# A change to a kernel

A Trainium2 kernel in raw Bass. Each change is traced through the code before it is run; then its result is given, and at the end why.

## The inputs

From the reference program:

~~~python
kernel_name = 'mk_adj_preln_d2_adj_r2_54a78e'
~~~

The reference program's inputs, by name, type and shape:

~~~text
x: float32 [8, 1024, 256]
adj: float32 [8, 1024, 1024]
L0_gnn_W: float32 [256, 512]
L1_gnn_W1: float32 [512, 256]
L1_gnn_b1: float32 [512]
L1_gnn_gamma: float32 [512]
L1_gnn_beta: float32 [512]
L1_gnn_W2: float32 [256, 512]
L1_gnn_b2: float32 [256]
~~~

## The kernel

This version passes the check below. Parts that the changes do not touch are left out, as marked.

~~~python
from contextlib import ExitStack
import concourse.bass as bass
from concourse import mybir
from concourse.alu_op_type import AluOpType as ALU
F32 = mybir.dt.float32
F32R = mybir.dt.float32r
ACT = mybir.ActivationFunctionType
P = 128
ACC_BANKS = 6
TP_BANKS = 2
SLOTS = 4
X_PARTS = 4
T_LAG = 3
EARLY = 4
DEG_EPS = 1e-6
LN_EPS = 1e-5
TINY = 1.1754944e-38
DMA = 16
def acc_order(NT, chunks, FT):
    order = [("Z", i) for i in range(NT)] + [("A", i) for i in range(NT)] + [("C1", i) for i in range(NT)]
    order += [("C2", c * FT + f) for c in range(chunks) for f in range(FT)]
    for i in range(NT + T_LAG + 1):
        if i < NT:
            order.append(("W1", i))
        if i > T_LAG:
            order.append(("W2", i - T_LAG - 1))
    order += [("C3", i) for i in range(NT)] + [("C4", i) for i in range(NT)]
    return {key: n for n, key in enumerate(order)}
def build(nc, x, adj, adj_t, w0, w1, w2, b1, b2, gamma, beta, ident, out):
    B, N, _ = adj.shape
    F = x.shape[2]
    D = w1.shape[2]
    NT = N // P
    FT = F // P
    DT = D // P
    CH = N // 512
    FP = F + 2
    NUM = acc_order(NT, CH, FT)
    PER = len(NUM)
    TPS = 2 * NT
    assert PER % ACC_BANKS == 0 and TPS % TP_BANKS == 0 and NT % SLOTS == 0 and D == 512
    with ExitStack() as ctx:
        def sb(name, shape, dt=F32):
            return ctx.enter_context(nc.sbuf_tensor(name, shape, dt))
        def sem(name):
            return ctx.enter_context(nc.semaphore(name))
        adj_in = sb("adj_in", [P, SLOTS, N])
        adjT_in = sb("adjT_in", [P, SLOTS, NT, P])
        H = sb("H", [P, NT, N], F32R)
        HT = sb("HT", [P, NT, N], F32R)
        x_sb = sb("x_sb", [P, NT, F])
        s_sb = sb("s_sb", [P, NT, F])
        fbuf = sb("fbuf", [P, NT * F])
        zb = sb("zb", [P, NT, F + 1])
        v_hi = sb("v_hi", [P, NT, FP], F32R)
        v_lo = sb("v_lo", [P, NT, F], F32R)
        g_hi = sb("g_hi", [P, NT, F], F32R)
        g_lo = sb("g_lo", [P, NT, F], F32R)
        w0_sb = sb("w0_sb", [P, FT, 2 * F])
        w1_sb = sb("w1_sb", [P, FT, D])
        w2_sb = sb("w2_sb", [P, DT, F])
# ... lines 62 to 67 left out
        h0 = sb("h0", [P, 3, F])
        u_sb = sb("u_sb", [P, 2, F])
        h_sb = sb("h_sb", [P, 2, F])
        v1_sb = sb("v1_sb", [P, D])
        t_sb = sb("t_sb", [P, T_LAG + 1, D])
        hnT = sb("hnT", [P, 2, DT, P])
        neg_half = sb("neg_half", [P, 1])
# ... lines 75 to 85 left out
        nmr = sb("nmr", [P, 2, NT])
        deg = sb("deg", [P, NT])
        deg_inv = sb("deg_inv", [P, NT])
        cnt = sb("cnt", [P, NT])
        b_inv = sb("b_inv", [P, NT])
        d_sum = sb("d_sum", [P, NT])
        d_pos = sb("d_pos", [P, NT])
        d_safe = sb("d_safe", [P, NT])
        d_rec = sb("d_rec", [P, NT])
        d_inv = sb("d_inv", [P, NT])
# ... lines 96 to 98 left out
        acc_banks = [ctx.enter_context(nc.psum_tensor(f"acc{k}", [P, 512], F32)) for k in range(ACC_BANKS)]
        tp_banks = [ctx.enter_context(nc.psum_tensor(f"tp{k}", [P, 512], F32)) for k in range(TP_BANKS)]
        def acc(key, i):
            return acc_banks[NUM[key, i] % ACC_BANKS]
# ... lines 103 to 111 left out
        acc_full = sem("acc_full")
        acc_drained = sem("acc_drained")
        tp_full = sem("tp_full")
        tp_drained = sem("tp_drained")
        ones_set = sem("ones_set")
# ... lines 117 to 139 left out
        h_split = sem("h_split")
        s_biased = sem("s_biased")
        s_ready = sem("s_ready")
        adjT_used = sem("adjT_used")
        cnt_guarded = sem("cnt_guarded")
        b_ready = sem("b_ready")
        g_hi_ready = sem("g_hi_ready")
        t_ready = sem("t_ready")
        t_stats = sem("t_stats")
        t_moments = sem("t_moments")
        t_ve = sem("t_ve")
        t_rstd = sem("t_rstd")
        n_ready = sem("n_ready")
        y_hi_ready = sem("y_hi_ready")
        def tile(b, i):
            return b * NT + (i + 1)
        def full(b, key, i):
            return b * PER + (NUM[key, i] + 1)
        def drained(b, key, i):
            return b * PER + (NUM[key, i] + 1 + ACC_BANKS)
        def bank_free(b, key, i):
            return b * PER + (NUM[key, i] + 1)
        def hn_group(b, i):
            return b * TPS + (NT + i)
        def h0_group(b, i):
            return b * TPS + i
        def loaded(b, i):
            return b * (DMA * NT // SLOTS) + DMA * (i // SLOTS + 1)
        block = ctx.enter_context(nc.Block())
        @block.sync
        def _(sp):
            def load_adj(b, i):
                sp.dma_start(adj_in[:, i % SLOTS, :], adj[b, i * P:(i + 1) * P, :]).then_inc(adj_loaded[i % SLOTS], DMA)
            def load_adjT(b, i):
                sp.dma_start(adjT_in[:, i % SLOTS, :, :], adj_t[b, i]).then_inc(adjT_loaded[i % SLOTS], DMA)
            def load_x(b):
                w = NT // X_PARTS
                for k in range(X_PARTS):
                    part = x[b, k * w * P:(k + 1) * w * P, :].rearrange("(i p) f -> p i f", p=P)
                    sp.dma_start(x_sb[:, k * w:(k + 1) * w, :], part).then_inc(x_loaded[k], DMA)
            def load_wrow(b):
                sp.dma_start(wrow[:, :], adj[b, 0:1, :].to_broadcast([P, N])).then_inc(wrow_loaded, DMA)
# ... lines 182 to 189 left out
            def graph(b, more):
                for i in range(SLOTS, NT):
                    sp.wait_ge(adj_used, tile(b, i - SLOTS))
                    load_adj(b, i)
                for i in range(SLOTS, NT):
                    sp.wait_ge(adjT_used, tile(b, i - SLOTS))
                    load_adjT(b, i)
                if more:
                    for i in range(SLOTS):
                        sp.wait_ge(adj_used, tile(b, NT - SLOTS + i))
                        load_adj(b + 1, i)
                    load_wrow(b + 1)
                    for i in range(SLOTS):
                        sp.wait_ge(adjT_used, tile(b, NT - SLOTS + i))
                        load_adjT(b + 1, i)
                    sp.wait_ge(x1_ready, tile(b, NT - 1))
                    load_x(b + 1)
                for i in range(NT):
                    sp.wait_ge(acc_drained, drained(b, "C4", i))
                    sp.dma_start(out[b, i * P:(i + 1) * P, :], s_sb[:, i, :]).then_inc(out_stored, DMA)
            with sp.Fori(0, B - 1) as b:
                graph(b, True)
            graph(B - 1, False)
            sp.wait_ge(out_stored, DMA * (B * NT + 1))
        @block.tensor
        def _(pe):
            def take_bank(b, key, i):
                pe.wait_ge(acc_drained, bank_free(b, key, i))
            def transpose_h0(b, i):
                g = h0_group(b, i)
                pe.wait_ge(tp_drained, g + 1)
                pe.wait_ge(h0_ready, tile(b, i))
                for f in range(FT):
                    last = nc.tensor.transpose(tp_banks[i % TP_BANKS][:, f * P:(f + 1) * P],
                                               h0[:, i % 3, f * P:(f + 1) * P], ident_sb[:, :])
                last.then_inc(tp_full, 1)
            def product_H(ps, lhs, hi, lo, k, done=False):
                nc.tensor.matmul(ps, lhs, hi, start=(k == 0), stop=False)
                last = nc.tensor.matmul(ps, lhs, lo, start=False, stop=(k == NT - 1))
                if k == NT - 1:
                    last.then_inc(acc_full, 1)
            def c1_step(b, e, k):
                ps = acc("C1", e)
                lhs = H[:, k, e * P:(e + 1) * P]
                nc.tensor.matmul(ps[:, 0:FP], lhs, v_hi[:, k, :], start=(k == 0), stop=False)
                last = nc.tensor.matmul(ps[:, 0:F], lhs, v_lo[:, k, :], start=False, stop=(k == NT - 1))
                if k == NT - 1:
                    last.then_inc(acc_full, 1)
            def c3_step(e, k):
                product_H(acc("C3", e)[:, 0:F], H[:, k, e * P:(e + 1) * P], v_hi[:, k, 0:F], v_lo[:, k, :], k)
            def c4_step(i, k):
                product_H(acc("C4", i)[:, 0:F], HT[:, k, i * P:(i + 1) * P], g_hi[:, k, :], g_lo[:, k, :], k)
            def graph(b, more):
                for i in range(NT):
                    take_bank(b, "Z", i)
                    pe.wait_ge(tp_drained, h0_group(b, i) + 1 + TP_BANKS)
                    for f in range(FT):
                        last = nc.tensor.matmul(acc("Z", i)[:, :], h0T[:, i, f, :], w0_sb[:, f, :],
# ... lines 248 to 251 left out
                for i in range(NT):
                    take_bank(b, "A", i)
                    pe.wait_ge(adjT_loaded[i % SLOTS], loaded(b, i))
                    for k in range(NT):
                        if i == 0:
                            pe.wait_ge(acc_drained, drained(b, "Z", k))
                        last = nc.tensor.matmul(acc("A", i)[:, 0:F + 1], adjT_in[:, i % SLOTS, k, :], zb[:, k, :],
                                                start=(k == 0), stop=(k == NT - 1))
                    last.then_inc(acc_full, 1)
                pe.wait_ge(H_set, tile(b, NT - 1))
                first = ACC_BANKS
                for e in range(first):
                    take_bank(b, "C1", e)
                    for k in range(NT - 2):
                        if e == 0:
                            pe.wait_ge(h_split, tile(b, k))
                        c1_step(b, e, k)
                for e in range(first):
                    for k in (NT - 2, NT - 1):
                        if e == 0:
                            pe.wait_ge(h_split, tile(b, k))
                        c1_step(b, e, k)
                for e in range(first, NT):
                    take_bank(b, "C1", e)
                    for k in range(NT):
                        c1_step(b, e, k)
                pe.wait_ge(adjT_used, tile(b, NT - 1))
                for c in range(CH):
                    for f in range(FT):
                        n = c * FT + f
                        take_bank(b, "C2", n)
                        for k in range(NT):
                            if n == 0:
                                pe.wait_ge(acc_drained, drained(b, "C1", k))
                            rhs = HT[:, k, c * 512:(c + 1) * 512]
                            nc.tensor.matmul(acc("C2", n)[:, :], g_hi[:, k, f * P:(f + 1) * P], rhs,
                                             start=(k == 0), stop=False)
                            last = nc.tensor.matmul(acc("C2", n)[:, :], g_lo[:, k, f * P:(f + 1) * P], rhs,
                                                    start=False, stop=(k == NT - 1))
                        last.then_inc(acc_full, 1)
                pe.wait_ge(w12_loaded, 2 * DMA)
                for i in range(NT + T_LAG + 1):
                    if i < NT:
# ... lines 295 to 308 left out
                    if i > T_LAG:
                        j = i - T_LAG - 1
                        take_bank(b, "W2", j)
                        pe.wait_ge(tp_drained, hn_group(b, j) + 1 + TP_BANKS)
                        for d in range(DT):
                            last = nc.tensor.matmul(acc("W2", j)[:, 0:F], hnT[:, j % 2, d, :], w2_sb[:, d, :],
                                                    start=(d == 0), stop=(d == DT - 1))
                        last.then_inc(acc_full, 1)
                for e in (0, 1):
                    take_bank(b, "C3", e)
                    for k in range(NT - 1):
                        if e == 0:
                            pe.wait_ge(acc_drained, drained(b, "W2", k))
                        c3_step(e, k)
                pe.wait_ge(acc_drained, drained(b, "W2", NT - 1))
                for e in (0, 1):
                    c3_step(e, NT - 1)
                for e in range(2, NT):
                    take_bank(b, "C3", e)
                    for k in range(NT):
                        c3_step(e, k)
                    if more and e >= 4:
                        transpose_h0(b + 1, e - 4)
                for i in (0, 1):
                    take_bank(b, "C4", i)
                    for k in range(NT - 1):
                        if i == 0:
                            pe.wait_ge(acc_drained, drained(b, "C3", k))
                        c4_step(i, k)
                pe.wait_ge(acc_drained, drained(b, "C3", NT - 1))
                for i in (0, 1):
                    c4_step(i, NT - 1)
                for i in range(2, NT):
                    take_bank(b, "C4", i)
                    for k in range(NT):
                        c4_step(i, k)
            pe.wait_ge(ident_loaded, DMA)
            for i in range(EARLY):
                transpose_h0(0, i)
            pe.wait_ge(w0_loaded, DMA)
            pe.wait_ge(ones_set, 3)
            with pe.Fori(0, B - 1) as b:
                graph(b, True)
            graph(B - 1, False)
        @block.scalar
        def _(act):
            def make_h0(b, i):
                act.wait_ge(x_ln, tile(b, i))
                if i >= 3:
                    act.wait_ge(tp_full, h0_group(b, i - 3) + 1)
                nc.scalar.activation(h0[:, i % 3, :], x_sb[:, i, :], ACT.Relu, bias=nmr[:, 0, i:i + 1],
                                     scale=rstd[:, 0, i:i + 1]).then_inc(h0_ready, 1)
            def take_h0T(b, i):
                act.wait_ge(tp_full, h0_group(b, i) + 1)
                nc.scalar.activation(h0T[:, i, :, :], tp_banks[i % TP_BANKS][:, 0:F], ACT.Copy).then_inc(tp_drained, 1)
            def graph(b, more):
                for i in range(NT):
                    act.wait_ge(acc_full, full(b, "Z", i))
                    nc.scalar.activation(za[:, i, :], acc("Z", i)[:, 0:F], ACT.Copy).then_inc(za_ready, 1)
                    if i < NT - EARLY:
                        take_h0T(b, EARLY + i)
                        if i + 1 < NT - EARLY:
                            make_h0(b, EARLY + i + 1)
                for i in range(NT):
                    act.wait_ge(x1_ln, tile(b, i))
                    if i >= 2:
                        act.wait_ge(h_split, tile(b, i - 2))
                        act.wait_ge(s_ready, tile(b, i - 2))
                    nc.scalar.activation(h_sb[:, i % 2, :], s_sb[:, i, :], ACT.Relu, bias=nmr[:, 1, i:i + 1],
                                         scale=rstd[:, 1, i:i + 1])
                    nc.scalar.activation(v_hi[:, i, 0:F], s_sb[:, i, :], ACT.Relu, bias=nmr[:, 1, i:i + 1],
                                         scale=rstd[:, 1, i:i + 1]).then_inc(h_ready, 1)
                for e in range(NT):
                    act.wait_ge(b_ready, tile(b, e))
                    nc.scalar.activation(g_hi[:, e, :], acc("C1", e)[:, 0:F], ACT.Copy,
                                         scale=b_inv[:, e:e + 1]).then_inc(g_hi_ready, 1)
                act.wait_ge(rows_loaded, 4 * DMA)
                for i in range(T_LAG, NT + T_LAG + 1):
                    if i < NT + T_LAG:
                        j = i - T_LAG
                        act.wait_ge(tp_full, hn_group(b, j) + 1)
                        for d in range(DT):
                            last = nc.scalar.activation(hnT[:, j % 2, d, :], tp_banks[j % TP_BANKS][:, d * P:(d + 1) * P],
                                                        ACT.Identity, bias=beta_sb[:, d:d + 1],
                                                        scale=gamma_sb[:, d:d + 1])
                        last.then_inc(tp_drained, 1)
                    if i > T_LAG:
                        j = i - T_LAG - 1
                        act.wait_ge(acc_full, full(b, "W2", j))
                        nc.scalar.activation(v_hi[:, j, 0:F], acc("W2", j)[:, 0:F], ACT.Copy).then_inc(y_hi_ready, 1)
                for e in range(NT):
                    act.wait_ge(acc_full, full(b, "C3", e))
                    nc.scalar.activation(g_hi[:, e, :], acc("C3", e)[:, 0:F], ACT.Copy,
                                         scale=b_inv[:, e:e + 1]).then_inc(g_hi_ready, 1)
                    if more:
                        if 1 <= e <= EARLY + 1:
                            make_h0(b + 1, e - 1)
                        if e >= NT - EARLY:
                            take_h0T(b + 1, e - (NT - EARLY))
            act.sem_inc(tp_drained, TP_BANKS)
            for i in range(EARLY + 1):
                make_h0(0, i)
                if i >= 1:
                    take_h0T(0, i - 1)
            for i in range(1, SLOTS):
                act.dma_start(adjT_in[:, i, :, :], adj_t[0, i]).then_inc(adjT_loaded[i], DMA)
            for dst, src in ((b1_sb, b1), (b2_sb, b2), (gamma_sb, gamma), (beta_sb, beta)):
                act.dma_start(dst[:, :], src).then_inc(rows_loaded, DMA)
# ... lines 417 to 422 left out
        def _(pool):
            def inverse_std(b, i, ln, mv, moments, ve_sem, rstd_sem):
                pool.wait_ge(moments, tile(b, i))
                if ln < 2:
                    nc.gpsimd.tensor_tensor(neg_mean[:, ln, i:i + 1], zero[:, :], mv[:, i, 0:1], ALU.subtract)
                nc.gpsimd.tensor_tensor(ve[:, ln, i:i + 1], mv[:, i, 1:2], eps[:, :], ALU.add).then_inc(ve_sem, 1)
                pool.wait_ge(ve_sem, tile(b, i))
                nc.gpsimd.tensor_tensor(rstd[:, ln, i:i + 1], ve[:, ln, i:i + 1], neg_half[:, :],
                                        ALU.pow).then_inc(rstd_sem, 1)
            def shift(b, i, ln, rstd_sem, ln_sem):
                pool.wait_ge(rstd_sem, tile(b, i))
                nc.gpsimd.tensor_tensor(nmr[:, ln, i:i + 1], neg_mean[:, ln, i:i + 1], rstd[:, ln, i:i + 1],
                                        ALU.mult).then_inc(ln_sem, 1)
            def ln_x(b, i):
                inverse_std(b, i, 0, x_mv, x_moments, x_ve, x_rstd)
                shift(b, i, 0, x_rstd, x_ln)
            def residual(b, i):
                pool.wait_ge(h_ready, tile(b, i))
                nc.gpsimd.tensor_tensor(s_sb[:, i, :], s_sb[:, i, :], b2_sb[:, :], ALU.add).then_inc(s_biased, 1)
                pool.wait_ge(s_biased, tile(b, i))
                nc.gpsimd.tensor_tensor(s_sb[:, i, :], s_sb[:, i, :], h_sb[:, i % 2, :], ALU.add).then_inc(s_ready, 1)
            def graph(b, more):
                for i in range(NT):
                    inverse_std(b, i, 1, x1_mv, x1_moments, x1_ve, x1_rstd)
                    shift(b, i, 1, x1_rstd, x1_ln)
                    if i >= 1:
                        residual(b, i - 1)
                residual(b, NT - 1)
                for i in range(NT + T_LAG + 1):
                    if i < NT:
                        inverse_std(b, i, 2, t_mv, t_moments, t_ve, t_rstd)
                    if more and i > T_LAG:
                        ln_x(b + 1, i - T_LAG - 1)
            nc.gpsimd.memset(zero[:, :], 0.0).then_inc(consts_set, 1)
            nc.gpsimd.memset(eps[:, :], LN_EPS).then_inc(consts_set, 1)
            nc.gpsimd.memset(neg_half[:, :], -0.5).then_inc(consts_set, 1)
            pool.wait_ge(consts_set, 3)
            for i in range(NT):
                ln_x(0, i)
# ... lines 462 to 466 left out
        def _(dve):
            def stats_x(b, i):
                dve.wait_ge(x_loaded[i * X_PARTS // NT], b * DMA + DMA)
                nc.vector.bn_stats(x_st[:, i, :], x_sb[:, i, :]).then_inc(x_stats, 1)
            def moments_x(i):
                nc.vector.bn_aggr(x_mv[:, i, :], x_st[:, i, :]).then_inc(x_moments, 1)
            def mask_rows(b, i):
                dve.wait_ge(adj_loaded[i % SLOTS], loaded(b, i))
                if i == 0:
                    dve.wait_ge(wrow_loaded, b * DMA + DMA)
                slot = adj_in[:, i % SLOTS, :]
                nc.vector.tensor_scalar(H[:, i, :], slot, 0.0, None, ALU.not_equal).then_inc(H_set, 1)
                dve.wait_ge(H_set, tile(b, i))
                nc.vector.scalar_tensor_tensor(out=slot, in0=slot, scalar=0.0, in1=wrow[:, :], op0=ALU.not_equal,
                                               op1=ALU.mult, accum_out=d_sum[:, i:i + 1]).then_inc(adj_used, 1)
            def invert_d(b):
                dve.wait_ge(adj_used, tile(b, NT - 1))
                nc.vector.tensor_scalar(d_pos[:, :], d_sum[:, :], 0.0, None, ALU.is_gt).then_inc(d_positive, 1)
                nc.vector.tensor_scalar(d_safe[:, :], d_sum[:, :], TINY, None, ALU.max).then_inc(d_guarded, 1)
                dve.wait_ge(d_guarded, b + 1)
                nc.vector.reciprocal(d_rec[:, :], d_safe[:, :]).then_inc(d_divided, 1)
                dve.wait_ge(d_divided, b + 1)
                nc.vector.tensor_tensor(d_inv[:, :], d_rec[:, :], d_pos[:, :], ALU.mult).then_inc(d_ready, 1)
            def split_h(b, i):
                dve.wait_ge(h_ready, tile(b, i))
                nc.vector.tensor_tensor(v_lo[:, i, :], h_sb[:, i % 2, :], v_hi[:, i, 0:F].bitcast(F32),
                                        ALU.subtract).then_inc(h_split, 1)
            def guard_count(b, e):
                dve.wait_ge(acc_full, full(b, "C1", e))
                nc.vector.tensor_scalar(cnt[:, e:e + 1], acc("C1", e)[:, F:F + 1], 1.0, None,
                                        ALU.max).then_inc(cnt_guarded, 1)
            def invert_count(b, e):
                dve.wait_ge(cnt_guarded, tile(b, e))
                nc.vector.reciprocal(b_inv[:, e:e + 1], cnt[:, e:e + 1]).then_inc(b_ready, 1)
            def split_g(key, e, parts):
                dve.wait_ge(g_hi_ready, parts)
                nc.vector.scalar_tensor_tensor(out=g_lo[:, e, :], in0=acc(key, e)[:, 0:F], scalar=b_inv[:, e:e + 1],
                                               in1=g_hi[:, e, :].bitcast(F32), op0=ALU.mult,
                                               op1=ALU.subtract).then_inc(acc_drained, 1)
            def graph(b, more):
                for i in range(NT):
                    dve.wait_ge(acc_full, full(b, "Z", i))
                    dve.wait_ge(za_ready, tile(b, i))
                    nc.vector.tensor_copy(zb[:, i, 0:F], acc("Z", i)[:, F:2 * F]).then_inc(acc_drained, 1)
                    if i % 2 == 0:
                        mask_rows(b, NT // 2 + i // 2)
                invert_d(b)
                for i in range(NT):
# ... lines 515 to 526 left out
                    nc.vector.scalar_tensor_tensor(out=s_sb[:, i, :], in0=u_sb[:, i % 2, :], scalar=0.0,
                                                   in1=x_sb[:, i, :], op0=ALU.max, op1=ALU.add).then_inc(x1_ready, 1)
                    dve.wait_ge(x1_ready, tile(b, i))
                    nc.vector.bn_stats(x1_st[:, i, :], s_sb[:, i, :]).then_inc(x1_stats, 1)
                    dve.wait_ge(ones_set, 3)
                    dve.wait_ge(x1_stats, tile(b, i))
                    nc.vector.bn_aggr(x1_mv[:, i, :], x1_st[:, i, :]).then_inc(x1_moments, 1)
                    if i >= 1:
                        split_h(b, i - 1)
                    dve.wait_ge(adjT_loaded[i % SLOTS], loaded(b, i))
                    nc.vector.tensor_scalar(HT[:, :, i * P:(i + 1) * P], adjT_in[:, i % SLOTS, :, :], 0.0, None,
                                            ALU.not_equal).then_inc(adjT_used, 1)
                split_h(b, NT - 1)
                guard_count(b, 0)
                invert_count(b, 0)
                for e in range(NT):
                    ahead = e + 1 < ACC_BANKS
                    if ahead:
                        guard_count(b, e + 1)
                    if e >= ACC_BANKS:
                        guard_count(b, e)
                        invert_count(b, e)
                    dve.wait_ge(b_ready, tile(b, e))
                    split_g("C1", e, b * (2 * NT) + (e + 1))
                    if ahead:
                        invert_count(b, e + 1)
                for c in range(CH):
                    for f in range(FT):
                        n = c * FT + f
                        dve.wait_ge(acc_full, full(b, "C2", n))
                        nc.vector.tensor_copy(uT[:, f, c * 512:(c + 1) * 512], acc("C2", n)[:, :]).then_inc(acc_drained, 1)
                dve.wait_ge(rows_loaded, 4 * DMA)
                dve.wait_ge(d_ready, b + 1)
                for i in range(NT + T_LAG + 1):
# ... lines 561 to 570 left out
                    if i < NT:
                        dve.wait_ge(acc_drained, drained(b, "W1", i))
                        if i > T_LAG:
                            dve.wait_ge(tp_full, hn_group(b, i - T_LAG - 1) + 1)
                        nc.vector.tensor_scalar(t_sb[:, i % (T_LAG + 1), :], v1_sb[:, :], 0.0, None, ALU.max).then_inc(t_ready, 1)
                        dve.wait_ge(t_ready, tile(b, i))
                        nc.vector.bn_stats(t_st[:, i, :], t_sb[:, i % (T_LAG + 1), :]).then_inc(t_stats, 1)
                        dve.wait_ge(ones_set, 3)
                        dve.wait_ge(t_stats, tile(b, i))
                        nc.vector.bn_aggr(t_mv[:, i, :], t_st[:, i, :]).then_inc(t_moments, 1)
                    if i > T_LAG:
                        j = i - T_LAG - 1
                        if more:
                            stats_x(b + 1, j)
                            dve.wait_ge(x_stats, tile(b + 1, j))
                        dve.wait_ge(y_hi_ready, tile(b, j))
                        nc.vector.tensor_tensor(v_lo[:, j, :], acc("W2", j)[:, 0:F], v_hi[:, j, 0:F].bitcast(F32),
                                                ALU.subtract).then_inc(acc_drained, 1)
                        if more:
                            moments_x(j)
                for e in range(NT):
                    split_g("C3", e, b * (2 * NT) + (NT + e + 1))
                for i in range(NT):
                    dve.wait_ge(acc_full, full(b, "C4", i))
                    dve.wait_ge(s_ready, tile(b, i))
                    nc.vector.scalar_tensor_tensor(out=s_sb[:, i, :], in0=acc("C4", i)[:, 0:F], scalar=d_inv[:, i:i + 1],
                                                   in1=s_sb[:, i, :], op0=ALU.mult, op1=ALU.add).then_inc(acc_drained, 1)
                    if more and i % 2 == 0:
                        mask_rows(b + 1, i // 2)
            nc.vector.memset(zb[:, :, F:F + 1], 1.0).then_inc(ones_set, 1)
            nc.vector.memset(v_hi[:, :, F:F + 1].bitcast(F32), 1.0).then_inc(ones_set, 1)
            nc.vector.memset(v_hi[:, :, F + 1:F + 2].bitcast(F32), 0.0).then_inc(ones_set, 1)
            dve.sem_inc(acc_drained, ACC_BANKS)
            for i in range(NT):
                stats_x(0, i)
# ... lines 606 to 612 left out
def kernel(x, adj, L0_gnn_W, L1_gnn_W1, L1_gnn_b1, L1_gnn_gamma, L1_gnn_beta, L1_gnn_W2, L1_gnn_b2):
# ... lines 614 to 617 left out
    B, N, _ = adj.shape
    F = x.shape[2]
    NT = N // P
    def rows_on_partitions(a):
        a = np.asarray(a)
        return np.ascontiguousarray(a.reshape(-1, P, a.shape[1]).transpose(1, 0, 2))
    def spread(v):
        return np.ascontiguousarray(np.broadcast_to(np.asarray(v), (P, len(v))))
    def per_partition(v):
        return np.ascontiguousarray(np.asarray(v).reshape(-1, P).T)
    W = np.asarray(L0_gnn_W)
# ... lines 629 to 642 left out
    args = [nc.dram_tensor(f"in_{k}", a.shape, mybir.dt.from_np(a.dtype), kind="ExternalInput").ap()
            for k, a in arrays.items()]
    out = nc.dram_tensor("out", x.shape, F32, kind="ExternalOutput").ap()
# ... lines 646 to 649 left out
~~~

## The check

Each version is built for the chip and then run in the instruction-level simulator with its race detector on. The run must end, and the outputs must be finite and agree with the reference within bounds. A version can fail by a data race, a semaphore race, a deadlock, NaN or inf, wrong values, a read of memory that it has not written, or a refusal by the build. The simulator fills memory that was never written with NaN and refuses most reads of bytes that still belong to an earlier tile.

## Change 1, to the kernel above

~~~diff
--- before.py
+++ after.py
@@ -11,6 +11,7 @@
 SLOTS = 4
 X_PARTS = 4
 T_LAG = 3
+FIRST = 5
 EARLY = 4
 DEG_EPS = 1e-6
 LN_EPS = 1e-5
@@ -34,7 +35,6 @@
     FT = F // P
     DT = D // P
     CH = N // 512
-    FP = F + 2
     NUM = acc_order(NT, CH, FT)
     PER = len(NUM)
     TPS = 2 * NT
@@ -52,10 +52,8 @@
         s_sb = sb("s_sb", [P, NT, F])
         fbuf = sb("fbuf", [P, NT * F])
         zb = sb("zb", [P, NT, F + 1])
-        v_hi = sb("v_hi", [P, NT, FP], F32R)
-        v_lo = sb("v_lo", [P, NT, F], F32R)
-        g_hi = sb("g_hi", [P, NT, F], F32R)
-        g_lo = sb("g_lo", [P, NT, F], F32R)
+        v_sb = sb("v_sb", [P, NT, 2, F], F32R)
+        g_sb = sb("g_sb", [P, NT, 2, F], F32R)
         w0_sb = sb("w0_sb", [P, FT, 2 * F])
         w1_sb = sb("w1_sb", [P, FT, D])
         w2_sb = sb("w2_sb", [P, DT, F])
@@ -68,6 +66,8 @@
         h0 = sb("h0", [P, 3, F])
         u_sb = sb("u_sb", [P, 2, F])
         h_sb = sb("h_sb", [P, 2, F])
+        low_sb = sb("low_sb", [P, 2, F])
+        sum_sb = sb("sum_sb", [P, 2, F])
         v1_sb = sb("v1_sb", [P, D])
         t_sb = sb("t_sb", [P, T_LAG + 1, D])
         hnT = sb("hnT", [P, 2, DT, P])
@@ -86,6 +86,8 @@
         nmr = sb("nmr", [P, 2, NT])
         deg = sb("deg", [P, NT])
         deg_inv = sb("deg_inv", [P, NT])
+        cnt_half = sb("cnt_half", [P, 2, NT])
+        cnt_sum = sb("cnt_sum", [P, NT])
         cnt = sb("cnt", [P, NT])
         b_inv = sb("b_inv", [P, NT])
         d_sum = sb("d_sum", [P, NT])
@@ -141,9 +143,15 @@
         s_biased = sem("s_biased")
         s_ready = sem("s_ready")
         adjT_used = sem("adjT_used")
+        half_counted = sem("half_counted")
+        rest_counted = sem("rest_counted")
+        cnt_summed = sem("cnt_summed")
         cnt_guarded = sem("cnt_guarded")
         b_ready = sem("b_ready")
+        low_scaled = sem("low_scaled")
         g_hi_ready = sem("g_hi_ready")
+        g_ready = sem("g_ready")
+        out_ready = sem("out_ready")
         t_ready = sem("t_ready")
         t_stats = sem("t_stats")
         t_moments = sem("t_moments")
@@ -163,6 +171,11 @@
             return b * TPS + (NT + i)
         def h0_group(b, i):
             return b * TPS + i
+        def g_tile(b, key, e):
+            return b * (2 * NT) + ((NT if key == "C3" else 0) + e + 1)
+        def low_tile(b, key, i):
+            return b * (3 * NT) + ({"C1": 0, "C3": NT, "C4": 2 * NT}[key] + i + 1)
+        COUNTS = NT + NT // 2
         def loaded(b, i):
             return b * (DMA * NT // SLOTS) + DMA * (i // SLOTS + 1)
         block = ctx.enter_context(nc.Block())
@@ -205,7 +218,7 @@
                     sp.wait_ge(x1_ready, tile(b, NT - 1))
                     load_x(b + 1)
                 for i in range(NT):
-                    sp.wait_ge(acc_drained, drained(b, "C4", i))
+                    sp.wait_ge(out_ready, tile(b, i))
                     sp.dma_start(out[b, i * P:(i + 1) * P, :], s_sb[:, i, :]).then_inc(out_stored, DMA)
             with sp.Fori(0, B - 1) as b:
                 graph(b, True)
@@ -223,22 +236,24 @@
                     last = nc.tensor.transpose(tp_banks[i % TP_BANKS][:, f * P:(f + 1) * P],
                                                h0[:, i % 3, f * P:(f + 1) * P], ident_sb[:, :])
                 last.then_inc(tp_full, 1)
-            def product_H(ps, lhs, hi, lo, k, done=False):
-                nc.tensor.matmul(ps, lhs, hi, start=(k == 0), stop=False)
-                last = nc.tensor.matmul(ps, lhs, lo, start=False, stop=(k == NT - 1))
+            def step(key, t, k):
+                lhs, rhs = (HT, g_sb) if key == "C4" else (H, v_sb)
+                last = nc.tensor.matmul(acc(key, t)[:, :], lhs[:, k, t * P:(t + 1) * P], rhs[:, k, :, :],
+                                        start=(k == 0), stop=(k == NT - 1))
                 if k == NT - 1:
                     last.then_inc(acc_full, 1)
-            def c1_step(b, e, k):
-                ps = acc("C1", e)
-                lhs = H[:, k, e * P:(e + 1) * P]
-                nc.tensor.matmul(ps[:, 0:FP], lhs, v_hi[:, k, :], start=(k == 0), stop=False)
-                last = nc.tensor.matmul(ps[:, 0:F], lhs, v_lo[:, k, :], start=False, stop=(k == NT - 1))
-                if k == NT - 1:
-                    last.then_inc(acc_full, 1)
-            def c3_step(e, k):
-                product_H(acc("C3", e)[:, 0:F], H[:, k, e * P:(e + 1) * P], v_hi[:, k, 0:F], v_lo[:, k, :], k)
-            def c4_step(i, k):
-                product_H(acc("C4", i)[:, 0:F], HT[:, k, i * P:(i + 1) * P], g_hi[:, k, :], g_lo[:, k, :], k)
+            def first_tiles(b, key, tiles, early, sem_, count):
+                for t in range(tiles):
+                    take_bank(b, key, t)
+                    for k in range(early):
+                        if t == 0:
+                            pe.wait_ge(sem_, count(k))
+                        step(key, t, k)
+                for t in range(tiles):
+                    for k in range(early, NT):
+                        if t == 0:
+                            pe.wait_ge(sem_, count(k))
+                        step(key, t, k)
             def graph(b, more):
                 for i in range(NT):
                     take_bank(b, "Z", i)
@@ -259,22 +274,11 @@
                                                 start=(k == 0), stop=(k == NT - 1))
                     last.then_inc(acc_full, 1)
                 pe.wait_ge(H_set, tile(b, NT - 1))
-                first = ACC_BANKS
-                for e in range(first):
-                    take_bank(b, "C1", e)
-                    for k in range(NT - 2):
-                        if e == 0:
-                            pe.wait_ge(h_split, tile(b, k))
-                        c1_step(b, e, k)
-                for e in range(first):
-                    for k in (NT - 2, NT - 1):
-                        if e == 0:
-                            pe.wait_ge(h_split, tile(b, k))
-                        c1_step(b, e, k)
-                for e in range(first, NT):
+                first_tiles(b, "C1", FIRST, NT - 2, h_split, lambda k: tile(b, k))
+                for e in range(FIRST, NT):
                     take_bank(b, "C1", e)
                     for k in range(NT):
-                        c1_step(b, e, k)
+                        step("C1", e, k)
                 pe.wait_ge(adjT_used, tile(b, NT - 1))
                 for c in range(CH):
                     for f in range(FT):
@@ -282,11 +286,11 @@
                         take_bank(b, "C2", n)
                         for k in range(NT):
                             if n == 0:
-                                pe.wait_ge(acc_drained, drained(b, "C1", k))
+                                pe.wait_ge(g_ready, g_tile(b, "C1", k))
                             rhs = HT[:, k, c * 512:(c + 1) * 512]
-                            nc.tensor.matmul(acc("C2", n)[:, :], g_hi[:, k, f * P:(f + 1) * P], rhs,
+                            nc.tensor.matmul(acc("C2", n)[:, :], g_sb[:, k, 0, f * P:(f + 1) * P], rhs,
                                              start=(k == 0), stop=False)
-                            last = nc.tensor.matmul(acc("C2", n)[:, :], g_lo[:, k, f * P:(f + 1) * P], rhs,
+                            last = nc.tensor.matmul(acc("C2", n)[:, :], g_sb[:, k, 1, f * P:(f + 1) * P], rhs,
                                                     start=False, stop=(k == NT - 1))
                         last.then_inc(acc_full, 1)
                 pe.wait_ge(w12_loaded, 2 * DMA)
@@ -314,39 +318,23 @@
                             last = nc.tensor.matmul(acc("W2", j)[:, 0:F], hnT[:, j % 2, d, :], w2_sb[:, d, :],
                                                     start=(d == 0), stop=(d == DT - 1))
                         last.then_inc(acc_full, 1)
-                for e in (0, 1):
-                    take_bank(b, "C3", e)
-                    for k in range(NT - 1):
-                        if e == 0:
-                            pe.wait_ge(acc_drained, drained(b, "W2", k))
-                        c3_step(e, k)
-                pe.wait_ge(acc_drained, drained(b, "W2", NT - 1))
-                for e in (0, 1):
-                    c3_step(e, NT - 1)
+                first_tiles(b, "C3", 2, NT - 1, acc_drained, lambda k: drained(b, "W2", k))
                 for e in range(2, NT):
                     take_bank(b, "C3", e)
                     for k in range(NT):
-                        c3_step(e, k)
-                    if more and e >= 4:
-                        transpose_h0(b + 1, e - 4)
-                for i in (0, 1):
-                    take_bank(b, "C4", i)
-                    for k in range(NT - 1):
-                        if i == 0:
-                            pe.wait_ge(acc_drained, drained(b, "C3", k))
-                        c4_step(i, k)
-                pe.wait_ge(acc_drained, drained(b, "C3", NT - 1))
-                for i in (0, 1):
-                    c4_step(i, NT - 1)
+                        step("C3", e, k)
+                    if more and e >= NT - EARLY:
+                        transpose_h0(b + 1, e - (NT - EARLY))
+                first_tiles(b, "C4", 2, NT - 1, g_ready, lambda k: g_tile(b, "C3", k))
                 for i in range(2, NT):
                     take_bank(b, "C4", i)
                     for k in range(NT):
-                        c4_step(i, k)
+                        step("C4", i, k)
             pe.wait_ge(ident_loaded, DMA)
             for i in range(EARLY):
                 transpose_h0(0, i)
             pe.wait_ge(w0_loaded, DMA)
-            pe.wait_ge(ones_set, 3)
+            pe.wait_ge(ones_set, 1)
             with pe.Fori(0, B - 1) as b:
                 graph(b, True)
             graph(B - 1, False)
@@ -361,6 +349,21 @@
             def take_h0T(b, i):
                 act.wait_ge(tp_full, h0_group(b, i) + 1)
                 nc.scalar.activation(h0T[:, i, :, :], tp_banks[i % TP_BANKS][:, 0:F], ACT.Copy).then_inc(tp_drained, 1)
+            def count(b, n, e, half):
+                act.wait_ge(adjT_used, tile(b, (half + 1) * NT // 2 - 1))
+                if n >= 4:
+                    act.wait_ge(half_counted, b * COUNTS + (n - 3))
+                nc.scalar.activation(t_sb[:, n % 4, :], HT[:, e, half * N // 2:(half + 1) * N // 2].bitcast(F32),
+                                     ACT.Copy, accum_out=cnt_half[:, half, e:e + 1]).then_inc(half_counted, 1)
+            def scale_low(b, key, i, scales):
+                act.wait_ge(acc_full, full(b, key, i))
+                if i >= 2:
+                    act.wait_ge(acc_drained, drained(b, key, i - 2))
+                nc.scalar.activation(low_sb[:, i % 2, :], acc(key, i)[:, F:2 * F], ACT.Copy,
+                                     scale=scales[:, i:i + 1]).then_inc(low_scaled, 1)
+            def make_g_hi(b, key, e):
+                act.wait_ge(acc_drained, drained(b, key, e))
+                nc.scalar.activation(g_sb[:, e, 0, :], sum_sb[:, e % 2, :], ACT.Copy).then_inc(g_hi_ready, 1)
             def graph(b, more):
                 for i in range(NT):
                     act.wait_ge(acc_full, full(b, "Z", i))
@@ -376,12 +379,19 @@
                         act.wait_ge(s_ready, tile(b, i - 2))
                     nc.scalar.activation(h_sb[:, i % 2, :], s_sb[:, i, :], ACT.Relu, bias=nmr[:, 1, i:i + 1],
                                          scale=rstd[:, 1, i:i + 1])
-                    nc.scalar.activation(v_hi[:, i, 0:F], s_sb[:, i, :], ACT.Relu, bias=nmr[:, 1, i:i + 1],
+                    nc.scalar.activation(v_sb[:, i, 0, :], s_sb[:, i, :], ACT.Relu, bias=nmr[:, 1, i:i + 1],
                                          scale=rstd[:, 1, i:i + 1]).then_inc(h_ready, 1)
-                for e in range(NT):
-                    act.wait_ge(b_ready, tile(b, e))
-                    nc.scalar.activation(g_hi[:, e, :], acc("C1", e)[:, 0:F], ACT.Copy,
-                                         scale=b_inv[:, e:e + 1]).then_inc(g_hi_ready, 1)
+                    if i >= NT // 2:
+                        for n in (2 * i - NT, 2 * i - NT + 1):
+                            count(b, n, n, 0)
+                for n in range(NT, COUNTS):
+                    count(b, n, n - NT // 2, 1)
+                act.wait_ge(b_ready, b + 1)
+                for e in range(NT + 1):
+                    if e < NT:
+                        scale_low(b, "C1", e, b_inv)
+                    if e >= 1:
+                        make_g_hi(b, "C1", e - 1)
                 act.wait_ge(rows_loaded, 4 * DMA)
                 for i in range(T_LAG, NT + T_LAG + 1):
                     if i < NT + T_LAG:
@@ -395,16 +405,19 @@
                     if i > T_LAG:
                         j = i - T_LAG - 1
                         act.wait_ge(acc_full, full(b, "W2", j))
-                        nc.scalar.activation(v_hi[:, j, 0:F], acc("W2", j)[:, 0:F], ACT.Copy).then_inc(y_hi_ready, 1)
-                for e in range(NT):
-                    act.wait_ge(acc_full, full(b, "C3", e))
-                    nc.scalar.activation(g_hi[:, e, :], acc("C3", e)[:, 0:F], ACT.Copy,
-                                         scale=b_inv[:, e:e + 1]).then_inc(g_hi_ready, 1)
+                        nc.scalar.activation(v_sb[:, j, 0, :], acc("W2", j)[:, 0:F], ACT.Copy).then_inc(y_hi_ready, 1)
+                for e in range(NT + 1):
+                    if e < NT:
+                        scale_low(b, "C3", e, b_inv)
+                    if e >= 1:
+                        make_g_hi(b, "C3", e - 1)
                     if more:
                         if 1 <= e <= EARLY + 1:
                             make_h0(b + 1, e - 1)
-                        if e >= NT - EARLY:
+                        if NT - EARLY <= e < NT:
                             take_h0T(b + 1, e - (NT - EARLY))
+                for i in range(NT):
+                    scale_low(b, "C4", i, d_inv)
             act.sem_inc(tp_drained, TP_BANKS)
             for i in range(EARLY + 1):
                 make_h0(0, i)
@@ -441,6 +454,9 @@
                 nc.gpsimd.tensor_tensor(s_sb[:, i, :], s_sb[:, i, :], b2_sb[:, :], ALU.add).then_inc(s_biased, 1)
                 pool.wait_ge(s_biased, tile(b, i))
                 nc.gpsimd.tensor_tensor(s_sb[:, i, :], s_sb[:, i, :], h_sb[:, i % 2, :], ALU.add).then_inc(s_ready, 1)
+            def finish(b, i):
+                pool.wait_ge(acc_drained, drained(b, "C4", i))
+                nc.gpsimd.tensor_tensor(s_sb[:, i, :], s_sb[:, i, :], sum_sb[:, i % 2, :], ALU.add).then_inc(out_ready, 1)
             def graph(b, more):
                 for i in range(NT):
                     inverse_std(b, i, 1, x1_mv, x1_moments, x1_ve, x1_rstd)
@@ -453,6 +469,8 @@
                         inverse_std(b, i, 2, t_mv, t_moments, t_ve, t_rstd)
                     if more and i > T_LAG:
                         ln_x(b + 1, i - T_LAG - 1)
+                for i in range(NT):
+                    finish(b, i)
             nc.gpsimd.memset(zero[:, :], 0.0).then_inc(consts_set, 1)
             nc.gpsimd.memset(eps[:, :], LN_EPS).then_inc(consts_set, 1)
             nc.gpsimd.memset(neg_half[:, :], -0.5).then_inc(consts_set, 1)
@@ -489,20 +507,40 @@
                 nc.vector.tensor_tensor(d_inv[:, :], d_rec[:, :], d_pos[:, :], ALU.mult).then_inc(d_ready, 1)
             def split_h(b, i):
                 dve.wait_ge(h_ready, tile(b, i))
-                nc.vector.tensor_tensor(v_lo[:, i, :], h_sb[:, i % 2, :], v_hi[:, i, 0:F].bitcast(F32),
+                nc.vector.tensor_tensor(v_sb[:, i, 1, :], h_sb[:, i % 2, :], v_sb[:, i, 0, :].bitcast(F32),
                                         ALU.subtract).then_inc(h_split, 1)
-            def guard_count(b, e):
-                dve.wait_ge(acc_full, full(b, "C1", e))
-                nc.vector.tensor_scalar(cnt[:, e:e + 1], acc("C1", e)[:, F:F + 1], 1.0, None,
-                                        ALU.max).then_inc(cnt_guarded, 1)
-            def invert_count(b, e):
-                dve.wait_ge(cnt_guarded, tile(b, e))
-                nc.vector.reciprocal(b_inv[:, e:e + 1], cnt[:, e:e + 1]).then_inc(b_ready, 1)
-            def split_g(key, e, parts):
-                dve.wait_ge(g_hi_ready, parts)
-                nc.vector.scalar_tensor_tensor(out=g_lo[:, e, :], in0=acc(key, e)[:, 0:F], scalar=b_inv[:, e:e + 1],
-                                               in1=g_hi[:, e, :].bitcast(F32), op0=ALU.mult,
-                                               op1=ALU.subtract).then_inc(acc_drained, 1)
+            def invert_counts(b):
+                dve.wait_ge(adjT_used, tile(b, NT - 1))
+                nc.vector.tensor_reduce(cnt_half[:, 1, 0:NT // 2], HT[:, 0:NT // 2, N // 2:N].bitcast(F32),
+                                        mybir.AxisListType.X, ALU.add).then_inc(rest_counted, 1)
+                dve.wait_ge(rest_counted, b + 1)
+                dve.wait_ge(half_counted, b * COUNTS + COUNTS)
+                nc.vector.tensor_tensor(cnt_sum[:, :], cnt_half[:, 0, :], cnt_half[:, 1, :],
+                                        ALU.add).then_inc(cnt_summed, 1)
+                dve.wait_ge(cnt_summed, b + 1)
+                nc.vector.tensor_scalar(cnt[:, :], cnt_sum[:, :], 1.0, None, ALU.max).then_inc(cnt_guarded, 1)
+                dve.wait_ge(cnt_guarded, b + 1)
+                nc.vector.reciprocal(b_inv[:, :], cnt[:, :]).then_inc(b_ready, 1)
+                dve.wait_ge(b_ready, b + 1)
+            def add_parts(b, key, i, scales):
+                dve.wait_ge(low_scaled, low_tile(b, key, i))
+                if key == "C4" and i >= 2:
+                    dve.wait_ge(out_ready, tile(b, i - 2))
+                nc.vector.scalar_tensor_tensor(out=sum_sb[:, i % 2, :], in0=acc(key, i)[:, 0:F],
+                                               scalar=scales[:, i:i + 1], in1=low_sb[:, i % 2, :], op0=ALU.mult,
+                                               op1=ALU.add).then_inc(acc_drained, 1)
+            def make_g_lo(b, key, e):
+                dve.wait_ge(g_hi_ready, g_tile(b, key, e))
+                nc.vector.tensor_tensor(g_sb[:, e, 1, :], sum_sb[:, e % 2, :], g_sb[:, e, 0, :].bitcast(F32),
+                                        ALU.subtract).then_inc(g_ready, 1)
+            def make_g(b, key):
+                for e in range(NT + 1):
+                    if e >= 2 and e < NT:
+                        dve.wait_ge(g_ready, g_tile(b, key, e - 2))
+                    if e < NT:
+                        add_parts(b, key, e, b_inv)
+                    if e >= 1:
+                        make_g_lo(b, key, e - 1)
             def graph(b, more):
                 for i in range(NT):
                     dve.wait_ge(acc_full, full(b, "Z", i))
@@ -528,7 +566,7 @@
                                                    in1=x_sb[:, i, :], op0=ALU.max, op1=ALU.add).then_inc(x1_ready, 1)
                     dve.wait_ge(x1_ready, tile(b, i))
                     nc.vector.bn_stats(x1_st[:, i, :], s_sb[:, i, :]).then_inc(x1_stats, 1)
-                    dve.wait_ge(ones_set, 3)
+                    dve.wait_ge(ones_set, 1)
                     dve.wait_ge(x1_stats, tile(b, i))
                     nc.vector.bn_aggr(x1_mv[:, i, :], x1_st[:, i, :]).then_inc(x1_moments, 1)
                     if i >= 1:
@@ -537,19 +575,8 @@
                     nc.vector.tensor_scalar(HT[:, :, i * P:(i + 1) * P], adjT_in[:, i % SLOTS, :, :], 0.0, None,
                                             ALU.not_equal).then_inc(adjT_used, 1)
                 split_h(b, NT - 1)
-                guard_count(b, 0)
-                invert_count(b, 0)
-                for e in range(NT):
-                    ahead = e + 1 < ACC_BANKS
-                    if ahead:
-                        guard_count(b, e + 1)
-                    if e >= ACC_BANKS:
-                        guard_count(b, e)
-                        invert_count(b, e)
-                    dve.wait_ge(b_ready, tile(b, e))
-                    split_g("C1", e, b * (2 * NT) + (e + 1))
-                    if ahead:
-                        invert_count(b, e + 1)
+                invert_counts(b)
+                make_g(b, "C1")
                 for c in range(CH):
                     for f in range(FT):
                         n = c * FT + f
@@ -575,7 +602,7 @@
                         nc.vector.tensor_scalar(t_sb[:, i % (T_LAG + 1), :], v1_sb[:, :], 0.0, None, ALU.max).then_inc(t_ready, 1)
                         dve.wait_ge(t_ready, tile(b, i))
                         nc.vector.bn_stats(t_st[:, i, :], t_sb[:, i % (T_LAG + 1), :]).then_inc(t_stats, 1)
-                        dve.wait_ge(ones_set, 3)
+                        dve.wait_ge(ones_set, 1)
                         dve.wait_ge(t_stats, tile(b, i))
                         nc.vector.bn_aggr(t_mv[:, i, :], t_st[:, i, :]).then_inc(t_moments, 1)
                     if i > T_LAG:
@@ -584,22 +611,18 @@
                             stats_x(b + 1, j)
                             dve.wait_ge(x_stats, tile(b + 1, j))
                         dve.wait_ge(y_hi_ready, tile(b, j))
-                        nc.vector.tensor_tensor(v_lo[:, j, :], acc("W2", j)[:, 0:F], v_hi[:, j, 0:F].bitcast(F32),
-                                                ALU.subtract).then_inc(acc_drained, 1)
+                        nc.vector.tensor_tensor(v_sb[:, j, 1, :], acc("W2", j)[:, 0:F],
+                                                v_sb[:, j, 0, :].bitcast(F32), ALU.subtract).then_inc(acc_drained, 1)
                         if more:
                             moments_x(j)
-                for e in range(NT):
-                    split_g("C3", e, b * (2 * NT) + (NT + e + 1))
-                for i in range(NT):
-                    dve.wait_ge(acc_full, full(b, "C4", i))
-                    dve.wait_ge(s_ready, tile(b, i))
-                    nc.vector.scalar_tensor_tensor(out=s_sb[:, i, :], in0=acc("C4", i)[:, 0:F], scalar=d_inv[:, i:i + 1],
-                                                   in1=s_sb[:, i, :], op0=ALU.mult, op1=ALU.add).then_inc(acc_drained, 1)
+                make_g(b, "C3")
+                for i in range(NT):
+                    if i == 0:
+                        dve.wait_ge(g_ready, g_tile(b, "C3", NT - 1))
+                    add_parts(b, "C4", i, d_inv)
                     if more and i % 2 == 0:
                         mask_rows(b + 1, i // 2)
             nc.vector.memset(zb[:, :, F:F + 1], 1.0).then_inc(ones_set, 1)
-            nc.vector.memset(v_hi[:, :, F:F + 1].bitcast(F32), 1.0).then_inc(ones_set, 1)
-            nc.vector.memset(v_hi[:, :, F + 1:F + 2].bitcast(F32), 0.0).then_inc(ones_set, 1)
             dve.sem_inc(acc_drained, ACC_BANKS)
             for i in range(NT):
                 stats_x(0, i)
~~~

### Trace

1. Hunks in order.
 - Constants: `FIRST = 5` added, `FP` removed.
 - `v_hi`/`v_lo` become `v_sb [P,NT,2,F]`; `g_hi`/`g_lo` become `g_sb`.
 - New buffers: `low_sb`, `sum_sb`, `cnt_half`, `cnt_sum`.
 - New semaphores: `half_counted`, `rest_counted`, `cnt_summed`, `low_scaled`, `g_ready`, `out_ready`. New indices: `g_tile`, `low_tile`, `COUNTS`.
 - SP: stores wait `out_ready`.
 - PE: one 512-column `step`; `first_tiles`; C2 and C4 wait `g_ready`; `ones_set` target is 1.
 - ACT: `count`, `scale_low`, `make_g_hi`; C3 loop has NT+1 trips; a C4 loop is added.
 - Pool: `finish`.
 - DVE: `invert_counts`, `add_parts`, `make_g_lo`, `make_g`; per-tile counts, `s_ready` wait and two memsets removed.

2. Sizes. `acc("Z", i)[:, F:2 * F]` in a 512-column bank fits F=256, FT=2. `PER = 7*NT + CH*FT` must divide by 6; NT=8 gives 56+4=60. NT=16 would need 128 KiB each for `H` and `HT`. So NT=8, N=1024, CH=2, `COUNTS`=12, and `HT[..., N//2]` is 512 elements, matching a `t_sb` slot.

3. Space, bytes per partition. `adj_in`, `adjT_in`, `H`, `HT`: 98304. `x_sb`, `s_sb`, `fbuf`: 24576, giving 122880. `zb` 8224: 131104. `v_sb`, `g_sb` 32768: 163872. Weights 12288: 176160. The omitted rows, taken as `wrow` 4096, ident 512, b1 2048, b2 1024, gamma/beta 32: 183872. `h0` 3072, four two-slot buffers 8192: 195136. `v1_sb`, `t_sb`, `hnT` 14336: 209472. Small statistics are about 1600: about 211100. The Trainium skill's SBUF page gives 224 KiB less 16 KiB of scratch, about 208 KiB. This fits, narrowly, if `za`, `h0T` and `uT` are views of `fbuf`; their declarations are left out. The growth itself is about 4 KiB.

4. Do the counts sum the right axis? A uses `adjT_in[:, slot, k, :]` as stationary, so partition p of block k is column kP+p. `HT[p,e,n]` is therefore H[n, eP+p], and the free sum is the column count that C1's ones column gave. Half 0 spans row tiles 0..3 and waits `tile(b, 3)`; half 1 waits `tile(b, 7)`. At i=4, n=0,1; at i=7, n=6,7; then n=8..11 cover e=4..7 of half 1. DVE reduces e=0..3 of half 1. All 16 entries are written before `cnt_sum` reads them, behind `half_counted` 12b+12 and `rest_counted`.

5. `t_sb` as scratch: n=4 waits 12b+1 (count 0 complete), n=11 waits 12b+8 (count 7). DVE's later `t_sb` writes follow its wait for 12b+12. In the next batch, the old slots' transposes are behind ACT's `tp_full` waits, and DVE's reads precede the DVE increments ACT waited on. Partly left out: graph. The printed waits order these uses.

6. Can counting deadlock? ACT at i=4 needs `adjT_used` for tile 3; DVE issues it at its trip 3, before the statistics ACT's i=4 depends on. Tile 7 is issued after `split_h(6)`, whose `h_ready` ACT gave before its i=7 counts. No cycle.

7. PE C1. First C1 number is 16. `take_bank` of tile 0 needs A2 drained, tile 4 A6, tile 5 A7, tile 6 C1 0. Five tiles are opened before k=6,7. Drain of C1 0 needs `b_ready`, which does not need any C1 result. Each matmul writes one whole 2 KiB bank, one `start` at k=0; columns 0:256 hold the high product and 256:512 the low one. The moving operand is 2x256 contiguous elements, 512, within the limit.

8. `scale_low` and `add_parts`. ACT waits `acc_full`, reads the bank's upper half, increments `low_scaled`; DVE waits `low_tile` before touching the same bank, then increments `acc_drained`. C1 gives 24b+1..8, C3 24b+9..16, C4 24b+17..24, in issue order. No two engines touch one bank together. PE refills only after `acc_drained`.

9. `low_sb`: e=0,1 free; e=2 waits drained 0; e=7 waits drained 5. Phase changes C1 to C3 and C3 to C4 follow `make_g_hi(7)`, which waited drained 7. C4 to the next C1 is closed by `b_ready`, a later DVE result.

10. `sum_sb`: `add_parts(2)` waits `g_ready` 0, whose producer waited `g_hi_ready` 0, so both readers finished. Trip 7 waits `g_ready` 5. C3's start follows C2 `acc_full`, which follows PE's wait for all C1 `g_ready`. C4 i=0 waits C3's last `g_ready`; i=2 waits `out_ready` 0; i=7 waits 5. In the next batch, DVE has waited for `h_ready`, reached through Pool work after `finish(7)`.

11. Handshake cycle? ACT order is low(0), low(1), hi(0), low(2), hi(1). DVE order is add(0), add(1), lo(0), wait g(0), add(2), lo(1). Each item needs only earlier ones. At the ends ACT does hi(7), DVE lo(7). `g_tile` runs 16b+1..8 and 16b+9..16.

12. The removed `dve.wait_ge(s_ready, ...)`: does `finish(7)` see `residual(7)`'s sum? The only other `s_ready` waits reach tile NT-3. Pool then executes `inverse_std(b, 0, 2, ...)` and waits its `t_ve`. The Trainium skill's GPSIMD page says each core goes on only after its own share and completion needs all eight, and the tensor-engine page calls GPSIMD per-Q7 strict FIFO. So that later completion implies the residual add landed.

13. Other reuse. `mask_rows(b+1, 0)` overwrites `H` after C4 `low_scaled`, past C3's `acc_full`. `g_sb` and `HT` rewrites next batch follow ACT's wait on every C4 `acc_full`, relayed to DVE. `v_sb` is rewritten after C3 finished. `d_inv` is read by ACT after DVE passed `d_ready`, and its next write follows `low_scaled`. `s_sb` is stored only after `out_ready`; the next-batch store guard lies in omitted lines.

14. C3 and C4 progress. C3 tile 6 needs C3 0 drained, and the first two tiles close without it. C4 tile 0 needs C3 2 drained. ACT's `make_h0(b+1, 3)` at e=4 needs transpose 0, issued after C3 tile 4; `take_h0T` stops at e=7 through `e < NT`. Pool reaches `finish` after `ln_x` items fed in the W phase.

15. Operands: Pool's add is SBUF only; ACT and DVE read PSUM, one PSUM tensor each; `bitcast(F32)` keeps 4 bytes; `tensor_reduce` goes along the free axis. The two removed memsets would feed nothing now, and `ones_set` 1 covers `zb`.

16. Weighing: no certain fault was found. Riskiest new access is `finish` reading `s_sb[:, 7, :]` without its own `s_ready` wait, closed by `pool.wait_ge(ve_sem, tile(b, i))` in the later inverse_std. Residual doubts are the tight space and builder handling of the new reduce and accumulator operands. The forecast is a pass.

Verdict before the run: it passes the check (chance of passing: 84 in 100).

### Result

The version passed the check.

## Why change 1 passed

A near version failed with a data race:

~~~text
RaceCondition: Single-core race (core 0)
READ(HT) without proper synchronization with prior op WRITE(HT) which is DVE instruction #108, but this READ is only synchronized with DVE instructions through #106.
Prior Instruction I-3211 : DVE TensorScalarPtr wait:S[adjT_loaded3]>=R[DVE_tmp_2967] out=[dt.float32r@HT_set+896:[[8192, 128], [1024, 8], [1, 128]]] in=[dt.float32@adjT_in_set+3072:[[4096, 128], [1, 1024]], 0] op0=AluOpType.not_equal reverse0=False op1=AluOpType.bypass reverse1=False apply_transpose=False is_tensor_scalar_addr=False is_scalar_tensor_tensor=False is_tensor_tensor_scan=False negate_second_output=False  update:S[adjT_used]++1
[cut]
~~~

From that version to this one:

~~~diff
--- before.py
+++ after.py
@@ -511,4 +511,5 @@
                                         ALU.subtract).then_inc(h_split, 1)
             def invert_counts(b):
+                dve.wait_ge(adjT_used, tile(b, NT - 1))
                 nc.vector.tensor_reduce(cnt_half[:, 1, 0:NT // 2], HT[:, 0:NT // 2, N // 2:N].bitcast(F32),
                                         mybir.AxisListType.X, ALU.add).then_inc(rest_counted, 1)
~~~

The easiest place to break is the DVE's own read of `HT` in `invert_counts`. The last `HT` tile is written by the `tensor_scalar` that increments `adjT_used`. `split_h(b, NT - 1)` follows, then the new `tensor_reduce` reads `HT[:, 0:NT // 2, N // 2:N]`, which includes that tile. The line `dve.wait_ge(adjT_used, tile(b, NT - 1))` makes the read wait for the write's completion.

The near version differs by that line alone. Its message names as prior write I-3211, DVE instruction #108, at `HT_set+896` with update `adjT_used`. Offset 896 is tile 7, the last. The read was synchronised only through #106. The message cuts off the reader, which is likely the reduce: ACT's `count` and the PE have their own `adjT_used` waits.

The deciding rule comes from the message: queue order on the DVE does not synchronise a read with a prior write. The Trainium skill's VectorE page agrees that DRAIN does not make a same-engine read-after-write safe. It also measured that one intervening DVE op removes the stale read, and `split_h` stands between here, so harm on a chip is unclear and not run.

The ACT side is kept by `act.wait_ge(adjT_used, tile(b, (half + 1) * NT // 2 - 1))`, and the joined sums by `half_counted` and `rest_counted`.

The trace in hindsight. The forecast was right, but no step named the line that decides the near version. Step 4 says "DVE reduces e=0..3 of half 1" and tests only when the counts are written, not whether the reduce sees the last `HT` tile. Step 16 put the riskiest access at `finish` instead. The recount holds: 12 ACT counts plus 4 reduced rows fill 16 entries, PER is 60, and C1 starts at 16. Step 3 rested on unprinted declarations, and step 5 and step 13 partly on left-out lines. The result settles that the build accepts the space and the new reduce and accumulator operands, and that the checker accepts `finish` without its own `s_ready` wait. It settles nothing about the chip.

To carry over. When a change moves a reduction onto data that the same DVE queue has just written, find the semaphore wait between the last write and the new read, even with another DVE instruction between them.
